# A change to a kernel

A Trainium2 kernel in raw Bass. Each change is traced through the code before it is run; then its result is given, and at the end why.

## The inputs

The reference program's inputs, by name, type and shape:

~~~text
x: float32 [8, 256, 128]
ctx_1024: float32 [8, 64, 128]
mask_1x1xSxS2_fk1: float32 [1, 1, 256, 64]
mask_BxSxS2_bk1: bool [8, 256, 64]
L0_xattn_wq: float32 [128, 128]
L0_xattn_bq: float32 [128]
L0_xattn_wk: float32 [128, 128]
L0_xattn_bk: float32 [128]
L0_xattn_wv: float32 [128, 128]
L0_xattn_bv: float32 [128]
L0_xattn_wo: float32 [128, 128]
L0_xattn_bo: float32 [128]
L0_ffn_n1_w: float32 [128]
L0_ffn_n2_w: float32 [128]
L0_ffn_wq: float32 [128, 128]
L0_ffn_wk: float32 [128, 128]
L0_ffn_wv: float32 [128, 128]
L0_ffn_wo: float32 [128, 128]
L0_ffn_qn_w: float32 [8]
L0_ffn_kn_w: float32 [8]
L0_ffn_gate_w: float32 [4, 128]
L0_ffn_e0_up: float32 [256, 128]
L0_ffn_e0_down: float32 [128, 256]
L0_ffn_e1_w1: float32 [256, 128]
L0_ffn_e1_w2: float32 [256, 128]
L0_ffn_e1_down: float32 [128, 256]
L0_ffn_e2_l1: float32 [256, 128]
L0_ffn_e2_l2: float32 [256, 256]
L0_ffn_e2_l3: float32 [256, 256]
L0_ffn_e2_l4: float32 [128, 256]
L0_ffn_e3_down: float32 [128, 128]
L0_ffn_e3_up: float32 [256, 128]
L0_ffn_e3_out: float32 [128, 256]
L1_xattn_wq: float32 [16, 128, 64]
L1_xattn_bq: float32 [16, 64]
L1_xattn_wk: float32 [16, 128, 64]
L1_xattn_bk: float32 [16, 64]
L1_xattn_wv: float32 [16, 128, 64]
L1_xattn_bv: float32 [16, 64]
L1_xattn_wo: float32 [1024, 128]
L1_xattn_bo: float32 [128]
L1_ffn_gate_w: float32 [128, 8]
L1_ffn_w1: float32 [8, 128, 512]
L1_ffn_w3: float32 [8, 128, 512]
L1_ffn_w2: float32 [8, 512, 128]
L2_xattn_Wq: float32 [128, 128]
L2_xattn_bq: float32 [128]
L2_xattn_Wk: float32 [128, 128]
L2_xattn_bk: float32 [128]
L2_xattn_Wv: float32 [128, 128]
L2_xattn_bv: float32 [128]
L2_xattn_Wo: float32 [128, 128]
L2_xattn_bo: float32 [128]
L2_ffn_Wg: float32 [8, 128]
L2_ffn_W1: float32 [8, 256, 128]
L2_ffn_W2: float32 [8, 256, 128]
L2_ffn_W3: float32 [8, 128, 256]
L3_xattn_w_cq: float32 [128]
L3_xattn_b_cq: float32 []
L3_xattn_w_c: float32 [128]
L3_xattn_b_c: float32 []
L3_xattn_w_q: float32 [128]
L3_xattn_b_q: float32 []
L3_xattn_W_l: float32 [128, 512]
L3_xattn_b_l: float32 [128]
L3_ffn_gate_w: float32 [64, 128]
L3_ffn_gate_bias: float32 [64]
L3_ffn_eg_w: float32 [64, 64, 128]
L3_ffn_eu_w: float32 [64, 64, 128]
L3_ffn_ed_w: float32 [64, 128, 64]
L3_ffn_sg_w: float32 [128, 128]
L3_ffn_su_w: float32 [128, 128]
L3_ffn_sd_w: float32 [128, 128]
~~~

## The kernel

This version passes the check below. Parts that the changes do not touch are left out, as marked.

~~~python
from contextlib import ExitStack
import concourse.bass as bass
from concourse import mybir
F32 = mybir.dt.float32
BF16 = mybir.dt.bfloat16
U8 = mybir.dt.uint8
ALU = mybir.AluOpType
ACT = mybir.ActivationFunctionType
X = mybir.AxisListType.X
P = 128
B, S, D = 8, 256, 128
KEYS = 64
TILES = B * S // P
TPB = S // P
HEADS = 16
HD = D // HEADS
# ... lines 17 to 22 stand in the diff
        eng.wait_ge(sem, value)
def ds(i, n):
    return bass.ds(i * n, n)
class Memory:
    def __init__(self, nc, stack, tag=""):
        self.nc, self.stack, self.tag = nc, stack, tag
    def sb(self, name, shape, dt=F32):
        return self.stack.enter_context(self.nc.sbuf_tensor(self.tag + name, shape, dt))
    def ps(self, name, cols=512):
        return self.stack.enter_context(self.nc.psum_tensor(self.tag + name, [P, cols], F32))
    def sem(self, name):
        handle = self.stack.enter_context(self.nc.semaphore(self.tag + name))
        if self.tag:
            SPENT.append(handle.num)
        return handle
SPENT = []
def clear_spent(nc):
    with nc.Block() as block:
        @block.gpsimd
        def _(pool):
            nums = sorted(set(SPENT))
            while nums:
                n = 1
                while n < len(nums) and nums[n] == nums[0] + n:
                    n += 1
# ... lines 48 to 150 stand in the diff
        step(t, t, t // TPB)
    with eng.Fori(1, TILES // 4) as i:
        for r in range(4):
            step(i * 4 + r, r, i * 2 + r // TPB)
    for t in range(TILES, TILES + lags):
        step(t, t % 4, t // TPB)
def live(t, lag):
    return not isinstance(t, int) or 0 <= t - lag < TILES
def project_small(nc, tag, w, zT, ctx2T, ident, qT_all, kT_all, v2_all):
    with ExitStack() as stack:
# ... lines 161 to 164 left out
        q_done, q_out, k_done, v_done = m.sem("q_done"), m.sem("q_out"), m.sem("k_done"), m.sem("v_done")
        block = stack.enter_context(nc.Block())
        @block.tensor
        def _(pe):
# ... lines 169 to 175 left out
            for g in range(GROUPS):
                if g >= 2:
                    pe.wait_ge(q_out, g - 1)
                nc.tensor.matmul(pq[g % 2][:, :], w["wq"][:, :], zT[:, g * 512:(g + 1) * 512],
                                 start=True, stop=True).then_inc(q_done, 1)
        @block.scalar
        def _(act):
            act.wait_ge(k_done, 1)
            nc.scalar.activation(kT_all[:, :], pk[:, :], ACT.Identity, bias=w["bk"][:, 0:1])
            for g in range(GROUPS):
                act.wait_ge(q_done, g + 1)
                nc.scalar.activation(qT_all[:, g * 512:(g + 1) * 512], pq[g % 2][:, :], ACT.Identity,
                                     bias=w["bq"][:, 0:1]).then_inc(q_out, 1)
        @block.vector
        def _(dve):
# ... lines 191 to 197 stand in the diff
        kbd = [m.sb(f"kbd{i}", [P, HEADS, KEYS]) for i in range(2)]
        NA = D + HEADS
# ... lines 200 to 204 left out
        on = [m.sb(f"on{i}", [P, D]) for i in range(2)]
        onT = [m.sb(f"onT{i}", [P, P]) for i in range(2)]
        ps_s = [m.ps(f"ps_s{i}", 1024) for i in range(2)]
# ... lines 208 to 218 stand in the diff
                if not live(t, 0):
                    return
                if r % 2 == 0:
                    b2 = r // 2
                    wait(pool, s_done, t - 2)
                    nc.gpsimd.tensor_tensor(kbd[b2][:, :, :],
                                            kT_all[:, ds(b, KEYS)].unsqueeze(1).broadcast_to([P, HEADS, KEYS]),
                                            headmask.unsqueeze(2).broadcast_to([P, HEADS, KEYS]), ALU.mult)\
# ... lines 227 to 232 stand in the diff
            def step(t, r, b):
                p = r % 2
                if live(t, 0):
                    pe.wait_ge(q_ready, t + 1)
                    if r % 2 == 0:
                        pe.wait_ge(k_ready, b + 1)
                    wait(pe, s_used if neg is not None else sub_done, t - 1)
# ... lines 240 to 298 left out
        def _(dve):
# ... lines 300 to 302 left out
            for i in range(2):
                for half in range(2):
                    rows = slice(64 * half, 64 * half + 64)
                    for j in range(8):
                        c = j * NA + D + 2 * j + half
                        last = nc.vector.memset(vaug[i][rows, c:c + 1], 1.0)
            last.then_inc(zeroed, 1)
            def step(t, r, b):
# ... lines 311 to 316 stand in the diff
                    dve.wait_ge(s_done, t + 1)
                    wait(dve, t_done, t - 1)
                    s3 = ps_s[p][:, :].rearrange("p (h k) -> p h k", k=KEYS)
                    if neg is not None:
                        tile = neg[:, bass.ds(t, 1), :] if neg.shape[1] == TILES else neg[:, r % 2:r % 2 + 1, :]
                        nc.vector.scalar_tensor_tensor(out=sm[p][:, :, :], in0=s3, scalar=scale,
                                                       in1=tile.broadcast_to([P, HEADS, KEYS]),
                                                       op0=ALU.mult, op1=ALU.add).then_inc(s_used, 1)
# ... lines 325 to 341 left out
def project_wide(nc, tag, w, ctxT, kT_all, vT_all):
    with ExitStack() as stack:
# ... lines 344 to 346 left out
        block = stack.enter_context(nc.Block())
        @block.tensor
        def _(pe):
            n = 0
            for name in ("wk", "wv"):
                for j in range(8):
                    if n >= 4:
                        pe.wait_ge(out, n - 3)
                    nc.tensor.matmul(pb[n % 4][:, :], w[name][:, j * P:(j + 1) * P], ctxT[:, :],
                                     start=True, stop=True).then_inc(done, 1)
                    n += 1
        @block.scalar
        def _(act):
            n = 0
            for bias, dst in (("bk", kT_all), ("bv", vT_all)):
                for j in range(8):
                    act.wait_ge(done, n + 1)
# ... lines 364 to 370 stand in the diff
        qT = [m.sb(f"qT{i}", [P, 8, P]) for i in range(2)]
        kbd = [m.sb(f"kbd{i}", [P, 8, 2, KEYS]) for i in range(2)]
# ... lines 373 to 378 left out
        ps_q = m.ps("ps_q", 1024)
        ps_s = m.ps("ps_s", 1024)
# ... lines 381 to 391 stand in the diff
            for i in range(2):
# ... lines 393 to 398 stand in the diff
                    nc.gpsimd.tensor_tensor(tile, tile, den[r % 2][:, :].unsqueeze(2)
                                            .broadcast_to([P, HEADS, KEYS]), ALU.mult).then_inc(p_ready, 1)
            rotate(pool, step)
        @block.tensor
        def _(pe):
            def step(t, r, b):
                p = r % 2
                if live(t, 0):
                    wait(pe, qT_ready, t)
# ... lines 408 to 484 left out
        def _(dve):
            def step(t, r, b):
# ... lines 487 to 493 left out
                if live(t, 2):
# ... lines 495 to 498 left out
                    nc.vector.reciprocal(den[p][:, :], den[p][:, :]).then_inc(den_ready, 1)
                if live(t, 1):
                    dve.wait_ge(s_done, t)
                    wait(dve, t_done, t - 4)
# ... lines 503 to 505 left out
                    nc.vector.tensor_tensor(sm[(r - 1) % 4][:, :, :], s3,
                                            mx[1 - p][:, :].unsqueeze(2).broadcast_to([P, HEADS, KEYS]), ALU.subtract)\
# ... lines 508 to 513 stand in the diff
def project_self(nc, tag, w, zT, ident, qT_all, kT_all, v_all, eps_tile):
    with ExitStack() as stack:
        m = Memory(nc, stack, tag)
        zs = [m.sb(f"zs{i}", [P, P]) for i in range(2)]
        qk = m.sb("qk", [P, TILES, 2 * D])
        sq = [m.sb(f"sq{i}", [P, 2 * D]) for i in range(2)]
        ms = m.sb("ms", [P, TILES, 2 * HEADS])
        ps_p = [m.ps(f"ps_p{i}") for i in range(2)]
        ps_t = [m.ps(f"ps_t{i}") for i in range(2)]
        (z_ready, p_done, sq_ready, ms_ready, root_ready, n_ready, t_done, t_used) = (m.sem(n) for n in (
            "z_ready", "p_done", "sq_ready", "ms_ready", "root_ready", "n_ready", "t_done", "t_used"))
        block = stack.enter_context(nc.Block())
        msf = ms[:, :, :].rearrange("p a b -> p (a b)")
        @block.gpsimd
        def _(pool):
            with pool.Fori(0, TILES // 2) as i:
                for r in range(2):
                    t = i * 2 + r
                    pool.wait_ge(p_done, i * 2)
                    nc.gpsimd.tensor_copy(zs[r][:, :], zT[:, ds(t, P)]).then_inc(z_ready, 1)
# ... lines 534 to 551 left out
        def _(act):
            with act.Fori(0, TILES // 2) as i:
                for r in range(2):
                    t = i * 2 + r
                    act.wait_ge(p_done, t + 1)
                    act.wait_ge(ms_ready, i * 2)
                    nc.scalar.activation(sq[r][:, :], ps_p[r][:, 0:2 * D], ACT.Square).then_inc(sq_ready, 1)
            act.wait_ge(ms_ready, TILES)
            nc.scalar.activation(msf, msf, ACT.Sqrt, bias=eps_tile, scale=1.0 / HD).then_inc(root_ready, 1)
# ... lines 561 to 583 left out
    scale = float(HD) ** -0.5
# ... lines 585 to 596 left out
        on = m.sb("on", [P, D])
        onT = m.sb("onT", [P, P])
        ps_s = [m.ps(f"ps_s{i}") for i in range(2)]
        ps_t = [m.ps(f"ps_t{i}") for i in range(2)]
# ... lines 601 to 606 left out
        block = stack.enter_context(nc.Block())
# ... lines 608 to 762 left out
def attend_two_way(nc, tag, x, w, zT, ctxT, ctx_nat, ident, ones):
    with ExitStack() as stack:
# ... lines 765 to 770 left out
        zs = [m.sb(f"zs{i}", [P, S]) for i in two]
# ... lines 772 to 776 left out
        row = [m.sb(f"row{i}", [1, S]) for i in two]
        one = [m.sb(f"one{i}", [1, 2]) for i in two]
        c2q = [m.sb(f"c2q{i}", [P, S]) for i in two]
        prod = [m.sb(f"prod{i}", [P, S]) for i in two]
        tmp = [m.sb(f"tmp{i}", [P, S]) for i in two]
        q2c = [m.sb(f"q2c{i}", [P, 1]) for i in two]
        w14 = [m.sb(f"w14{i}", [P, D]) for i in two]
        ps_s = [m.ps(f"ps_s{i}") for i in two]
        ps_a = [m.ps(f"ps_a{i}") for i in two]
# ... lines 786 to 804 stand in the diff
            nc.tensor.matmul(ps_q[:, :], wq_bc[:, :], ctxT[:, :], start=True, stop=True).then_inc(qrow_done, 1)
            pe.wait_ge(set_up, 1)
            with pe.Fori(0, B // 2) as i:
                for r in two:
# ... lines 809 to 812 left out
                    last.then_inc(s_done, 1)
# ... lines 814 to 851 left out
        def _(dve):
# ... lines 853 to 863 left out
            with dve.Fori(0, B // 2) as i:
# ... lines 865 to 891 left out
                for r in two:
# ... lines 893 to 897 left out
                    nc.vector.tensor_scalar(row[r][:, :], row[r][:, :], one[r][:, 1:2], None, ALU.mult)\
                        .then_inc(row_ready, 1)
                for r in two:
                    dve.wait_ge(c2q_ready, i * 2 + r + 1)
                    nc.vector.tensor_tensor(tmp[r][:, :], zs[r][:, :], ps_c[r][:, S:2 * S], ALU.mult)
                    dve.drain()
                    nc.vector.reduce_sum(q2c[r][:, :], tmp[r][:, :], X)
                    dve.drain()
# ... lines 906 to 911 stand in the diff
                    nc.vector.tensor_tensor(xs, xs, ps_s[r][:, S:2 * S].rearrange("p (j d) -> p j d", d=D), ALU.add)\
                        .then_inc(x_done, 1)
def top2_gates(nc, m, dve, act_sem, dve_sem, L, e, G, E, rank, eps):
    sh = [P, TILES, E]
    sel, pick = m.sb("g_sel", sh), m.sb("g_pick", sh)
    rest, key = m.sb("g_rest", sh), m.sb("g_key", sh)
# ... lines 918 to 955 left out
def experts_gated(nc, tag, x, zT, L, rank, E, NF, w1, w3, w2):
    U = 2 * GROUPS * NF
    K = 2 * GROUPS
    with ExitStack() as stack:
# ... lines 960 to 965 left out
        G = m.sb("G", [P, TILES, E])
# ... lines 967 to 974 left out
        block = stack.enter_context(nc.Block())
        @block.sync
        def _(sp):
            def load(p, e):
                for dst, src in ((W1[e][:, :], w1), (W3[e][:, :], w3),
                                 (W2[e][:, :, :].rearrange("p a b -> p (a b)"), w2)):
                    sp.dma_start(dst, src[bass.ds(p * 2 + e, 1)].rearrange("a p n -> p (a n)"))\
                        .then_inc(w_loaded[e], 16)
            for e in range(2):
                load(0, e)
            with sp.Fori(1, E // 2) as p:
                for e in range(2):
                    sp.wait_ge(down_done, p * K - K + (e + 1) * GROUPS)
                    load(p, e)
# ... lines 989 to 1019 left out
        def _(act):
            act.wait_ge(logits_shifted, 1)
            e_flat = gate_exp[:, :, :].rearrange("p a b -> p (a b)")
            nc.scalar.activation(e_flat, e_flat, ACT.Exp).then_inc(gates_exp, 1)
            with act.Fori(0, E // 2) as p:
                for u in range(U):
                    act.wait_ge(up_done, p * 2 * U + 2 * u + 1)
                    if u >= 2:
                        act.wait_ge(h_ready, p * U + u - 1)
                    nc.scalar.activation(s[u % 2][:, :], ps_a[u % 2][:, :], ACT.Silu).then_inc(s_ready, 1)
# ... lines 1030 to 1054 left out
def experts_mixed(nc, tag, x, x2, w, zT, L, rank):
# ... lines 1056 to 1063 left out
    with ExitStack() as stack:
        m = Memory(nc, stack, tag)
        h = {n: m.sb("h_" + n, [P, 512]) for n in ACT_OPS + ("m0", "m1")}
        G = m.sb("G", [P, TILES, 4])
# ... lines 1068 to 1073 left out
        block = stack.enter_context(nc.Block())
# ... lines 1075 to 1113 left out
        def _(act):
            act.wait_ge(logits_shifted, 1)
            e_flat = gate_exp[:, :, :].rearrange("p a b -> p (a b)")
            nc.scalar.activation(e_flat, e_flat, ACT.Exp).then_inc(gates_exp, 1)
            with act.Fori(0, GROUPS) as g:
                for name in ACT_OPS:
                    act.wait_ge(block_done, g * len(HID) + HID.index(name) + 1)
                    gate = name[0] == "g"
                    nc.scalar.activation(h[name][:, :], bank[name][:, :], ACT.Tanh if gate else ACT.Gelu,
                                         scale=0.5 if gate else 1.0).then_inc(act_done, 1)
# ... lines 1124 to 1146 left out
def experts_many(nc, tag, x, zT, L, bias, eg, eu, ed, ident):
    E, W, GRP = 64, 64, 8
    ALL = E + 2
    CE = 6
# ... lines 1151 to 1154 left out
    with ExitStack() as stack:
        m = Memory(nc, stack, tag)
        zs = m.sb("zs", [P, P])
# ... lines 1158 to 1160 left out
        G = m.sb("G", [P, TILES, ALL])
# ... lines 1162 to 1169 left out
        ps_t = m.ps("ps_t")
# ... lines 1171 to 1175 left out
        block = stack.enter_context(nc.Block())
# ... lines 1177 to 1298 left out
def arrive(nc, sem, value):
    with nc.Block() as block:
        @block.sync
        def _(sp):
            sp.wait_ge(sem, value)
def build(nc, A, out, stages=99):
    with ExitStack() as top:
        m = Memory(nc, top)
        x = m.sb("x", [P, TILES, D])
        zT = m.sb("zT", [P, TILES * P])
        ident = m.sb("ident", [P, P])
# ... lines 1310 to 1316 stand in the diff
        ctx_nat = m.sb("ctx_nat", [KEYS, B, D])
        small2 = {n: m.sb("L2" + n, sh) for n, sh in (
            ("wq", [P, D]), ("wk", [P, D]), ("wv", [P, D]), ("wo", [P, D]), ("bq", [P, 1]), ("bk", [P, 1]),
            ("bv", [P, D]), ("bo", [P, D]))}
        two_way = {n: m.sb("L3" + n, sh) for n, sh in (
            ("w_cq", [P, 1]), ("w_c", [P, 1]), ("w_q", [P, 1]), ("b_cq", [P, 1]), ("b_c", [P, 1]), ("b_q", [P, 1]),
            ("wl", [P, 4, D]), ("b_l", [P, D]))}
# ... lines 1324 to 1333 stand in the diff
            ("wqkv", [P, 3 * D]), ("wo", [P, D]), ("qn", [P, 1]), ("kn", [P, 1]), ("n1", [P, 1]), ("n2", [P, 1]),
            ("gate", [P, 4]), ("e0_up", [P, 1, 256]), ("e0_down", [P, 2, D]), ("e1_w1", [P, 1, 256]),
# ... lines 1336 to 1338 left out
        small0 = {n: me.sb("L0" + n, sh) for n, sh in (
            ("wq", [P, D]), ("wk", [P, D]), ("wv", [P, D]), ("wo", [P, D]), ("bq", [P, 1]), ("bk", [P, 1]),
            ("bv", [P, D]), ("bo", [P, D]))}
        wide1 = {n: me.sb("L1" + n, sh) for n, sh in (
            ("wq", [P, 1024]), ("wk", [P, 1024]), ("wv", [P, 1024]), ("wo", [P, 8, D]), ("bq", [P, 8]), ("bk", [P, 8]),
            ("bv", [P, 8]), ("bo", [P, D]))}
        gate1 = me.sb("gate1", [P, 8])
        mask0 = me.sb("mask0", [P, TPB, KEYS])
        mask1 = me.sb("mask1", [P, TILES, KEYS], U8)
        neg1 = me.sb("neg1", [P, TILES, KEYS], BF16)
# ... lines 1349 to 1411 stand in the diff
                @block.sync
# ... lines 1413 to 1450 stand in the diff
        eg, eu = m.sb("eg", [P, 66 * 64]), m.sb("eu", [P, 66 * 64])
        ed = m.sb("ed", [P, 33, D])
        if stages >= 5:
# ... lines 1454 to 1480 stand in the diff
    import numpy as np
    c = lambda a: np.ascontiguousarray(a)
    rows = lambda v: c(np.broadcast_to(v.reshape(1, -1), (P, v.size)))
# ... lines 1484 to 1486 left out
    a = {"x": f["x"].reshape(-1, D), "ctx": f["ctx_1024"].reshape(-1, D),
# ... lines 1488 to 1491 left out
         "rank": np.tile(np.arange(8, 0, -1, dtype=np.float32), (P, 1)),
# ... lines 1493 to 1541 left out
~~~

## The check

Each version is built for the chip and then run in the instruction-level simulator with its race detector on. The run must end, and the outputs must be finite and agree with the reference within bounds. A version can fail by a data race, a semaphore race, a deadlock, NaN or inf, wrong values, a read of memory that it has not written, or a refusal by the build. The simulator fills memory that was never written with NaN and refuses most reads of bytes that still belong to an earlier tile.

## Change 1, to the kernel above

~~~diff
--- before.py
+++ after.py
@@ -17,6 +17,7 @@
 GROUP = 4
 GROUPS = TILES // GROUP
 BIG = 1.0e30
+EPS_LN, EPS_RMS = 1.0e-5, 1.1920929e-07
 KEEP = 32
 def wait(eng, sem, value):
     if not isinstance(value, int) or value > 0:
@@ -48,103 +49,119 @@
                 pool.sem_clear(range(nums[0], nums[0] + n))
                 nums = nums[n:]
     SPENT.clear()
-def normalise(nc, tag, src, ident, eps, center, out_natural=None, out_T=None, channel_scale=None,
-              gate_w=None, logits=None, eps_tile=None, after=None):
+def normalise(nc, tag, src, ident, root, out_T, center=True, second=None, out_natural=None, channel_scale=1.0,
+              gate_w=None, logits=None, arrived=None, ident_loaded=None, then=None, loads=None):
+    HALF = TILES // 2
     with ExitStack() as stack:
         m = Memory(nc, stack, tag)
         stats = m.sb("stats", [P, TILES, 6])
-        tmp = m.sb("tmp", [P, 5, TILES])
-        var = m.sb("var", [P, TILES])
-        std = m.sb("std", [P, TILES])
-        rstd = m.sb("rstd", [P, TILES])
-        zn = m.sb("zn", [P, GROUP, D])
-        zs = m.sb("zs", [P, GROUP * P])
-        ps_t = m.ps("ps_t")
-        ps_g = m.ps("ps_g")
-        var_ready, std_ready = m.sem("var_ready"), m.sem("std_ready")
+        sum2, dif, ssq, mean, dif2, var, std, rstd, std2, rstd2 = (m.sb(n, [P, TILES]) for n in (
+            "sum2", "dif", "ssq", "mean", "dif2", "var", "std", "rstd", "std2", "rstd2"))
+        scratch = m.sb("scratch", [P, 1])
+        zn = [m.sb(f"zn{i}", [P, GROUP, D]) for i in range(2)]
+        ps_t = [m.ps(f"ps_t{i}") for i in range(2)]
+        E = gate_w.shape[1] if gate_w is not None else 0
+        ps_g = m.ps("ps_g", max(512, TILES * E)) if gate_w is not None else None
+        var_ready, std_ready, rstd2_ready = m.sem("var_ready"), m.sem("std_ready"), m.sem("rstd2_ready")
         normed, turned = m.sem("normed"), m.sem("turned")
-        evacuated, logits_done, logits_out = m.sem("evacuated"), m.sem("logits_done"), m.sem("logits_out")
+        evacuated, logits_done = m.sem("evacuated"), m.sem("logits_done")
         block = stack.enter_context(nc.Block())
-        E = gate_w.shape[1] if gate_w is not None else 0
-        sum2, dif, ssq, mean, dif2 = (tmp[:, k, :] for k in range(5))
+        if loads is not None:
+            block.sync(loads)
         @block.vector
         def _(dve):
-            with dve.Fori(0, TILES) as t:
-                nc.vector.bn_stats(stats[:, bass.ds(t, 1), :].rearrange("p a b -> p (a b)"),
-                                   src[:, bass.ds(t, 1), :].rearrange("p a b -> p (a b)"))
-            dve.drain()
-            nc.vector.tensor_tensor(sum2, stats[:, :, 1], stats[:, :, 4], ALU.add)
-            nc.vector.tensor_tensor(dif, stats[:, :, 1], stats[:, :, 4], ALU.subtract)
-            nc.vector.tensor_tensor(ssq, stats[:, :, 2], stats[:, :, 5], ALU.add)
-            dve.drain()
-            nc.vector.tensor_scalar(mean, sum2, 0.5, None, ALU.mult)
-            nc.vector.scalar_tensor_tensor(out=dif2, in0=dif, scalar=0.25, in1=dif, op0=ALU.mult, op1=ALU.mult)
-            dve.drain()
-            last = nc.vector.scalar_tensor_tensor(out=var[:, :], in0=ssq, scalar=1.0 / D, in1=dif2,
-                                                  op0=ALU.mult, op1=ALU.add)
-            if not center:
+            for half in range(2):
+                h = slice(half * HALF, (half + 1) * HALF)
+                for t in range(half * HALF, (half + 1) * HALF):
+                    if arrived is not None and t % GROUP == 0:
+                        dve.wait_ge(arrived[t // GROUP], 16)
+                    nc.vector.bn_stats(stats[:, t, :], src[:, t, :])
                 dve.drain()
-                nc.vector.tensor_tensor(dif2, mean, mean, ALU.mult)
+                nc.vector.tensor_tensor(sum2[:, h], stats[:, h, 1], stats[:, h, 4], ALU.add)
+                nc.vector.tensor_tensor(dif[:, h], stats[:, h, 1], stats[:, h, 4], ALU.subtract)
+                nc.vector.tensor_tensor(ssq[:, h], stats[:, h, 2], stats[:, h, 5], ALU.add)
                 dve.drain()
-                last = nc.vector.tensor_tensor(var[:, :], var[:, :], dif2, ALU.add)
-            last.then_inc(var_ready, 1)
-            dve.wait_ge(std_ready, 1)
-            nc.vector.reciprocal(rstd[:, :], std[:, :])
-            dve.drain()
-            with dve.Fori(0, GROUPS) as g:
-                if out_T is not None:
-                    dve.wait_ge(turned, g)
+                nc.vector.tensor_scalar(mean[:, h], sum2[:, h], 0.5, None, ALU.mult)
+                nc.vector.scalar_tensor_tensor(out=dif2[:, h], in0=dif[:, h], scalar=0.25, in1=dif[:, h],
+                                               op0=ALU.mult, op1=ALU.mult)
+                dve.drain()
+                last = nc.vector.scalar_tensor_tensor(out=var[:, h], in0=ssq[:, h], scalar=1.0 / D, in1=dif2[:, h],
+                                                      op0=ALU.mult, op1=ALU.add)
+                if not center:
+                    dve.drain()
+                    nc.vector.tensor_tensor(dif2[:, h], mean[:, h], mean[:, h], ALU.mult)
+                    dve.drain()
+                    last = nc.vector.tensor_tensor(var[:, h], var[:, h], dif2[:, h], ALU.add)
+                last.then_inc(var_ready, 1)
+            for g in range(GROUPS):
+                if g % 2 == 0:
+                    half = g // 2
+                    h = slice(half * HALF, (half + 1) * HALF)
+                    dve.wait_ge(std_ready, half + 1)
+                    nc.vector.reciprocal(rstd[:, h], std[:, h])
+                    if out_natural is not None:
+                        nc.vector.reciprocal(rstd2[:, h], std2[:, h]).then_inc(rstd2_ready, 1)
+                    dve.drain()
+                if g >= 2:
+                    dve.wait_ge(turned, g - 1)
                 for j in range(GROUP):
                     t = g * GROUP + j
-                    one = bass.ds(t, 1)
-                    row = src[:, one, :].rearrange("p a b -> p (a b)")
-                    dst = zn[:, j, :] if out_T is not None else out_natural[:, one, :].rearrange("p a b -> p (a b)")
                     if center:
-                        last = nc.vector.tensor_scalar(dst, row, mean[:, one], rstd[:, one],
-                                                       ALU.subtract, ALU.mult)
+                        last = nc.vector.tensor_scalar(zn[g % 2][:, j, :], src[:, t, :], mean[:, t:t + 1],
+                                                       rstd[:, t:t + 1], ALU.subtract, ALU.mult)
                     else:
-                        last = nc.vector.tensor_scalar(dst, row, rstd[:, one], None, ALU.mult)
+                        last = nc.vector.tensor_scalar(zn[g % 2][:, j, :], src[:, t, :], rstd[:, t:t + 1], None,
+                                                       ALU.mult)
                 last.then_inc(normed, 1)
-                if gate_w is not None:
-                    dve.wait_ge(logits_done, g + 1)
-                    nc.vector.tensor_copy(logits[:, bass.ds(g * GROUP, GROUP), :],
-                                          ps_g[:, 0:GROUP * E].rearrange("p (a b) -> p a b", b=E))\
-                        .then_inc(logits_out, 1)
+            if gate_w is not None:
+                dve.wait_ge(logits_done, 1)
+                nc.vector.tensor_copy(logits[:, :, :], ps_g[:, 0:TILES * E].rearrange("p (a b) -> p a b", b=E))
         @block.scalar
         def _(act):
-            act.wait_ge(var_ready, 1)
-            nc.scalar.activation(std[:, :], var[:, :], ACT.Sqrt, bias=eps_tile).then_inc(std_ready, 1)
-            scale = 1.0 if channel_scale is None else channel_scale
-            if out_T is not None:
-                with act.Fori(0, GROUPS) as g:
-                    act.wait_ge(turned, g + 1)
-                    if gate_w is not None:
-                        act.wait_ge(logits_done, g)
-                        nc.scalar.activation(zs[:, :], ps_t[:, :], ACT.Copy, scale=scale)
-                    nc.scalar.activation(out_T[:, ds(g, GROUP * P)], ps_t[:, :], ACT.Copy, scale=scale)\
-                        .then_inc(evacuated, 1)
-        if out_T is not None:
-            @block.tensor
-            def _(pe):
-                with pe.Fori(0, GROUPS) as g:
-                    pe.wait_ge(normed, g + 1)
-                    pe.wait_ge(evacuated, g)
-                    for j in range(GROUP):
-                        last = nc.tensor.transpose(ps_t[:, j * P:(j + 1) * P], zn[:, j, :], ident)
-                    last.then_inc(turned, 1)
-                    if gate_w is not None:
-                        pe.wait_ge(evacuated, g + 1)
-                        pe.wait_ge(logits_out, g)
-                        for j in range(GROUP):
-                            last = nc.tensor.matmul(ps_g[:, j * E:(j + 1) * E], zs[:, j * P:(j + 1) * P],
-                                                    gate_w[:, :], start=True, stop=True)
-                        last.then_inc(logits_done, 1)
-        if after is not None:
+            nc.scalar.activation(scratch[:, :], root[1], ACT.Sqrt)
+            for half in range(2):
+                h = slice(half * HALF, (half + 1) * HALF)
+                act.wait_ge(var_ready, half + 1)
+                last = nc.scalar.activation(std[:, h], var[:, h], ACT.Sqrt, scale=root[0], bias=root[1])
+                if out_natural is not None:
+                    last = nc.scalar.activation(std2[:, h], var[:, h], ACT.Sqrt, scale=second[0], bias=second[1])
+                last.then_inc(std_ready, 1)
+            for g in range(GROUPS):
+                act.wait_ge(turned, g + 1)
+                nc.scalar.activation(out_T[:, g * 512:(g + 1) * 512], ps_t[g % 2][:, :], ACT.Copy, scale=channel_scale)\
+                    .then_inc(evacuated, 1)
+            if then is not None:
+                act.drain()
+                nc.scalar.activation(scratch[:, :], root[1], then)
+        @block.tensor
+        def _(pe):
+            def router(g):
+                pe.wait_ge(evacuated, g + 1)
+                for t in range(g * GROUP, (g + 1) * GROUP):
+                    last = nc.tensor.matmul(ps_g[:, t * E:(t + 1) * E], out_T[:, t * P:(t + 1) * P],
+                                            gate_w[:, :], start=True, stop=True)
+                return last
+            if ident_loaded is not None:
+                pe.wait_ge(ident_loaded, 16)
+            for g in range(GROUPS):
+                pe.wait_ge(normed, g + 1)
+                if g >= 2:
+                    pe.wait_ge(evacuated, g - 1)
+                for j in range(GROUP):
+                    last = nc.tensor.transpose(ps_t[g % 2][:, j * P:(j + 1) * P], zn[g % 2][:, j, :], ident)
+                last.then_inc(turned, 1)
+                if gate_w is not None and g > 0:
+                    router(g - 1)
+            if gate_w is not None:
+                router(GROUPS - 1).then_inc(logits_done, 1)
+        if out_natural is not None:
             @block.gpsimd
             def _(pool):
-                pool.wait_ge(normed, GROUPS)
-                x3, row = after
-                nc.gpsimd.tensor_tensor(x3, x3, row.unsqueeze(1).broadcast_to([P, TILES, D]), ALU.add)
+                for t in range(TILES):
+                    if t % HALF == 0:
+                        pool.wait_ge(rstd2_ready, t // HALF + 1)
+                    nc.gpsimd.tensor_scalar(out_natural[:, t, :], src[:, t, :], mean[:, t:t + 1],
+                                            rstd2[:, t:t + 1], ALU.subtract, ALU.mult)
 LAGS = 4
 def rotate(eng, step, lags=LAGS):
     for t in range(4):
@@ -191,7 +208,7 @@
             dve.wait_ge(v_done, 1)
             nc.vector.tensor_tensor(v2_all[:, :, :], pv[:, :].rearrange("p (b d) -> p b d", d=D),
                                     w["bv"][:, :].unsqueeze(1).broadcast_to([P, B, D]), ALU.add)
-def attend_small(nc, tag, x, w, qT_all, kT_all, v2_all, ident, headmask, scale, neg=None):
+def attend_small(nc, tag, x, w, qT_all, kT_all, v2_all, ident, headmask, scale, neg=None, loads=None):
     with ExitStack() as stack:
         m = Memory(nc, stack, tag)
         qs = [m.sb(f"qs{i}", [P, P]) for i in range(2)]
@@ -208,11 +225,13 @@
         ps_t = m.ps("ps_t", 1024)
         ps_o = m.ps("ps_o")
         ps_w = m.ps("ps_w")
-        (k_ready, v_ready, q_ready, s_done, s_used, sub_done, p_ready, t_done, pT_ready, o_done, on_ready,
+        (bias_added, k_ready, v_ready, q_ready, s_done, s_used, sub_done, p_ready, t_done, pT_ready, o_done, on_ready,
          ot_done, onT_ready, w_done, x_done, zeroed) = (m.sem(n) for n in (
-             "k_ready", "v_ready", "q_ready", "s_done", "s_used", "sub_done", "p_ready", "t_done", "pT_ready", "o_done",
+             "bias_added", "k_ready", "v_ready", "q_ready", "s_done", "s_used", "sub_done", "p_ready", "t_done", "pT_ready", "o_done",
              "on_ready", "ot_done", "onT_ready", "w_done", "x_done", "zeroed"))
         block = stack.enter_context(nc.Block())
+        if loads is not None:
+            block.sync(loads)
         @block.gpsimd
         def _(pool):
             def step(t, r, b):
@@ -227,6 +246,8 @@
                         .then_inc(k_ready, 1)
                 wait(pool, s_done, t - 1)
                 nc.gpsimd.tensor_copy(qs[r % 2][:, :], qT_all[:, ds(t, P)]).then_inc(q_ready, 1)
+                row = x[:, bass.ds(t, 1), :].rearrange("p a b -> p (a b)")
+                nc.gpsimd.tensor_tensor(row, row, w["bo"][:, :], ALU.add).then_inc(bias_added, 1)
             rotate(pool, step, 0)
         @block.tensor
         def _(pe):
@@ -311,6 +332,7 @@
                 p = r % 2
                 if live(t, 4):
                     dve.wait_ge(w_done, t - 3)
+                    dve.wait_ge(bias_added, t - 3)
                     row = x[:, bass.ds(t - 4, 1), :].rearrange("p a b -> p (a b)")
                     nc.vector.tensor_tensor(row, row, ps_w[:, 0:P], ALU.add).then_inc(x_done, 1)
                 if live(t, 0):
@@ -364,7 +386,7 @@
                     nc.scalar.activation(dst[:, j, :], pb[n % 4][:, :], ACT.Identity,
                                          bias=w[bias][:, j:j + 1]).then_inc(out, 1)
                     n += 1
-def attend_wide(nc, tag, x, w, zT, kT_all, vT_all, ident, neg, ident_b):
+def attend_wide(nc, tag, x, w, zT, kT_all, vT_all, ident, neg, ident_b, loads=None):
     scale = 0.125
     with ExitStack() as stack:
         m = Memory(nc, stack, tag)
@@ -381,11 +403,13 @@
         ps_t = m.ps("ps_t", 1024)
         ps_v = m.ps("ps_v", 512)
         ps_o = m.ps("ps_o", 512)
-        (zeroed, k_ready, v_ready, vw_done, vw_ready, q_done, qT_ready, s_done, sub_done, exp_done,
+        (bias_added, zeroed, k_ready, v_ready, vw_done, vw_ready, q_done, qT_ready, s_done, sub_done, exp_done,
          den_ready, p_ready, t_done, pT_ready, o_done, x_done) = (m.sem(n) for n in (
-             "zeroed", "k_ready", "v_ready", "vw_done", "vw_ready", "q_done", "qT_ready", "s_done",
+             "bias_added", "zeroed", "k_ready", "v_ready", "vw_done", "vw_ready", "q_done", "qT_ready", "s_done",
              "sub_done", "exp_done", "den_ready", "p_ready", "t_done", "pT_ready", "o_done", "x_done"))
         block = stack.enter_context(nc.Block())
+        if loads is not None:
+            block.sync(loads)
         @block.gpsimd
         def _(pool):
             nc.gpsimd.memset(vbd[:, :, :, :], 0.0)
@@ -393,6 +417,9 @@
                 last = nc.gpsimd.memset(kbd[i][:, :, :, :], 0.0)
             last.then_inc(zeroed, 1)
             def step(t, r, b):
+                if live(t, 0):
+                    row = x[:, bass.ds(t, 1), :].rearrange("p a b -> p (a b)")
+                    nc.gpsimd.tensor_tensor(row, row, w["bo"][:, :], ALU.add).then_inc(bias_added, 1)
                 if live(t, 2):
                     pool.wait_ge(den_ready, t - 1)
                     tile = sm[(r - 2) % 4][:, :, :]
@@ -508,6 +535,7 @@
                         .then_inc(sub_done, 1)
                 if live(t, 4):
                     dve.wait_ge(o_done, t - 3)
+                    dve.wait_ge(bias_added, t - 3)
                     row = x[:, bass.ds(t - 4, 1), :].rearrange("p a b -> p (a b)")
                     nc.vector.tensor_tensor(row, row, ps_o[:, 0:D], ALU.add).then_inc(x_done, 1)
             rotate(dve, step)
@@ -786,19 +814,25 @@
         ps_c = [m.ps(f"ps_c{i}") for i in two]
         ps_q = m.ps("ps_q")
         (wq_ready, qrow_done, set_up, slots_ready, s_done, sub_done, exp_done, a_ready, a_turned, aT_ready,
-         row_sub, row_exp, row_ready, c_done, c2q_ready, ready, o_done, x_done) = (m.sem(n) for n in (
+         row_sub, row_exp, row_ready, c_done, c2q_ready, ready, o_done, x_done, bias_added) = (m.sem(n) for n in (
              "wq_ready", "qrow_done", "set_up", "slots_ready", "s_done", "sub_done", "exp_done", "a_ready",
              "a_turned", "aT_ready", "row_sub", "row_exp", "row_ready", "c_done", "c2q_ready", "ready",
-             "o_done", "x_done"))
+             "o_done", "x_done", "bias_added"))
         block = stack.enter_context(nc.Block())
         @block.gpsimd
         def _(pool):
+            def bias(i):
+                for t in range(2 * TPB):
+                    row = x[:, bass.ds(i * 2 * TPB + t, 1), :].rearrange("p a b -> p (a b)")
+                    last = nc.gpsimd.tensor_tensor(row, row, w["b_l"][:, :], ALU.add)
+                last.then_inc(bias_added, 1)
             with pool.Fori(0, B // 2) as i:
                 pool.wait_ge(x_done, i * 2)
                 for r in two:
                     nc.gpsimd.tensor_copy(zs[r][:, :], zT[:, ds(i * 2 + r, S)])
                     nc.gpsimd.tensor_copy(cn[r][:, :], ctx_nat[:, bass.ds(i * 2 + r, 1), :]
                                           .rearrange("p a b -> p (a b)")).then_inc(slots_ready, 1)
+                bias(i)
         @block.tensor
         def _(pe):
             pe.wait_ge(wq_ready, 1)
@@ -906,6 +940,7 @@
                     nc.vector.scalar_tensor_tensor(out=w14[r][:, :], in0=w["wl"][:, 3, :], scalar=q2c[r][:, 0:1],
                                                    in1=w["wl"][:, 0, :], op0=ALU.mult, op1=ALU.add)
                     nc.vector.tensor_tensor(prod[r][:, :], zs[r][:, :], c2q[r][:, :], ALU.mult).then_inc(ready, 1)
+                dve.wait_ge(bias_added, i + 1)
                 for r in two:
                     dve.wait_ge(o_done, i * 2 + r + 1)
                     xs = x[:, bass.ds((i * 2 + r) * TPB, TPB), :]
@@ -1310,7 +1345,7 @@
         headmask = m.sb("headmask", [P, HEADS])
         rank = m.sb("rank", [P, 8])
         ones = m.sb("ones", [1, P])
-        eps = m.sb("eps", [P, 2])
+        eps = m.sb("eps", [P, 3])
         logits = {E: m.sb(f"logits{E}", [P, TILES, E]) for E in (4, 8, 64)}
         ctxT = m.sb("ctxT", [P, B * KEYS])
         ctx2T = m.sb("ctx2T", [P, B, 2, KEYS])
@@ -1324,10 +1359,12 @@
         gate2 = m.sb("gate2", [P, 8])
         gate3 = m.sb("gate3", [P, 64])
         bias3 = m.sb("bias3", [P, 64])
-        x_loaded, consts_loaded, early_loaded, late_loaded = (m.sem(n) for n in (
-            "x_loaded", "consts_loaded", "early_loaded", "late_loaded"))
-        stored = m.sem("stored")
-        eps_ln, eps_rms = eps[:, 0:1], eps[:, 1:2]
+        x_loaded = [m.sem(f"x_loaded{g}") for g in range(GROUPS)]
+        ident_loaded, first_loaded, soon_loaded, later_loaded = (m.sem(n) for n in (
+            "ident_loaded", "first_loaded", "soon_loaded", "later_loaded"))
+        many_loaded, stored = m.sem("many_loaded"), m.sem("stored")
+        root_ln, root_rms = (1.0, eps[:, 0:1]), (1.0, eps[:, 1:2])
+        root_both = (1.0 + EPS_RMS, eps[:, 2:3])
         early = ExitStack()
         me = Memory(nc, early)
         self_w = {n: me.sb("L0f" + n, sh) for n, sh in (
@@ -1349,63 +1386,37 @@
         causal = me.sb("causal", [P, P])
         causal_b = me.sb("causal_b", [P, P], BF16)
         ident_b = me.sb("ident_b", [P, P], BF16)
-        with ExitStack() as stack:
-            ms = Memory(nc, stack, "su_")
-            ctx_rows = ms.sb("ctx_rows", [P, B * KEYS // P, D])
-            ps_c = ms.ps("ps_c")
-            turned, made = ms.sem("turned"), ms.sem("made")
-            block = stack.enter_context(nc.Block())
-            n_const = []
+        whole = lambda tile: tile[tuple(slice(None) for _ in tile.shape)]
+        ctx_rows = me.sb("ctx_rows", [P, B * KEYS // P, D])
+        first = [(ctx_rows, A["ctx"].rearrange("(t p) d -> p t d", p=P)),
+                 (headmask, A["headmask"]), (mask0, A["mask0"].rearrange("(t p) k -> p t k", p=P))]
+        first += [(t, A["L0" + k]) for k, t in small0.items()]
+        first += [(causal, A["causal"]), (rank, A["rank"]), (mask1, A["mask1"].rearrange("(t p) k -> p t k", p=P)),
+                  (ctx_nat, A["ctx"].rearrange("(b k) d -> k b d", k=KEYS))]
+        soon = [(t, A["L0f" + k]) for k, t in self_w.items()] + [(t, A["L1" + k]) for k, t in wide1.items()]
+        soon += [(gate1, A["gate1"])]
+        later = [(t, A["L2" + k]) for k, t in small2.items()] + [(t, A["L3" + k]) for k, t in two_way.items()]
+        later += [(gate2, A["gate2"]), (gate3, A["gate3"]), (bias3, A["bias3"])]
+        with nc.Block() as block:
             @block.sync
             def _(sp):
-                sp.dma_start(x[:, :, :], A["x"].rearrange("(t p) d -> p t d", p=P)).then_inc(x_loaded, 16)
-                for dst, name in ((self_w, "L0f"), (wide1, "L1")):
-                    for key, tile in dst.items():
-                        sp.dma_start(tile[tuple(slice(None) for _ in tile.shape)], A[name + key])\
-                            .then_inc(early_loaded, 16)
-                sp.dma_start(gate1[:, :], A["gate1"]).then_inc(early_loaded, 16)
-                for dst, name in ((small2, "L2"), (two_way, "L3")):
-                    for key, tile in dst.items():
-                        sp.dma_start(tile[tuple(slice(None) for _ in tile.shape)], A[name + key])\
-                            .then_inc(late_loaded, 16)
-                for tile, key in ((gate2, "gate2"), (gate3, "gate3"), (bias3, "bias3")):
-                    sp.dma_start(tile[:, :], A[key]).then_inc(late_loaded, 16)
-            @block.scalar
-            def _(act):
-                loads = [(ctx_rows[:, :, :], A["ctx"].rearrange("(t p) d -> p t d", p=P)),
-                         (ctx_nat[:, :, :], A["ctx"].rearrange("(b k) d -> k b d", k=KEYS)),
-                         (ident[:, :], A["ident"]), (headmask[:, :], A["headmask"]), (rank[:, :], A["rank"]),
-                         (causal[:, :], A["causal"]), (mask0[:, :, :], A["mask0"].rearrange("(t p) k -> p t k", p=P)),
-                         (mask1[:, :, :], A["mask1"].rearrange("(t p) k -> p t k", p=P))]
-                loads += [(t[tuple(slice(None) for _ in t.shape)], A["L0" + k]) for k, t in small0.items()]
-                for dst, src in loads:
-                    act.dma_start(dst, src).then_inc(consts_loaded, 16)
-                n_const.append(16 * len(loads))
-            @block.tensor
-            def _(pe):
-                pe.wait_ge(consts_loaded, n_const[0])
-                for i in range(B * KEYS // P):
-                    last = nc.tensor.transpose(ps_c[:, i * P:(i + 1) * P], ctx_rows[:, i, :], ident[:, :])
-                last.then_inc(turned, 1)
+                for g in range(GROUPS):
+                    tiles = slice(g * GROUP, (g + 1) * GROUP)
+                    sp.dma_start(x[:, tiles, :], A["x"].rearrange("(t p) d -> p t d", p=P)[:, tiles, :])\
+                        .then_inc(x_loaded[g], 16)
+                    if g == 0:
+                        sp.dma_start(ident[:, :], A["ident"]).then_inc(ident_loaded, 16)
             @block.vector
             def _(dve):
-                nc.vector.memset(eps[:, 0:1], 1.0e-5)
-                nc.vector.memset(eps[:, 1:2], 1.1920929e-07)
+                nc.vector.memset(eps[:, 0:1], EPS_LN)
+                nc.vector.memset(eps[:, 1:2], EPS_RMS)
+                nc.vector.memset(eps[:, 2:3], EPS_LN * EPS_RMS)
                 nc.vector.memset(ones[:, :], 1.0)
-                dve.wait_ge(consts_loaded, n_const[0])
-                nc.vector.tensor_copy(ident_b[:, :], ident[:, :])
-                nc.vector.tensor_scalar(causal_b[:, :], causal[:, :], BIG, -BIG, ALU.mult, ALU.add)
-                nc.vector.tensor_scalar(mask0[:, :, :], mask0[:, :, :], -1.0e9, None, ALU.mult)
-                nc.vector.tensor_scalar(neg1[:, :, :], mask1[:, :, :], BIG, -BIG, ALU.mult, ALU.add)
-                dve.wait_ge(turned, 1)
-                nc.vector.tensor_copy(ctxT[:, :], ps_c[:, :])
-                for i in range(2):
-                    nc.vector.tensor_copy(ctx2T[:, :, i, :], ps_c[:, :].rearrange("p (b k) -> p b k", k=KEYS))
-            @block.gpsimd
-            def _(pool):
-                pool.wait_ge(x_loaded, 16)
-        n_early = 16 * (len(self_w) + len(wide1) + 1)
-        n_late = 16 * (len(small2) + len(two_way) + 3)
+        def load(tiles, loaded):
+            def program(sp):
+                for tile, src in tiles:
+                    sp.dma_start(whole(tile), src).then_inc(loaded, 16)
+            return program
         idn, hm = ident[:, :], headmask[:, :]
         def finish():
             with nc.Block() as block:
@@ -1413,38 +1424,66 @@
                 def _(sp):
                     sp.dma_start(out.rearrange("(t p) d -> p t d", p=P), x[:, :, :]).then_inc(stored, 16)
                     sp.wait_ge(stored, 16)
-        normalise(nc, "n0_", x, idn, 1e-5, True, out_T=zT, eps_tile=eps_ln, after=(x[:, :, :], small0["bo"][:, :]))
+        normalise(nc, "n0_", x, idn, root_ln, zT, arrived=x_loaded, ident_loaded=ident_loaded, then=ACT.Exp,
+                  loads=load(first, first_loaded))
+        with ExitStack() as stack:
+            ms = Memory(nc, stack, "su_")
+            ps_c = ms.ps("ps_c")
+            turned, masked, copied = ms.sem("turned"), ms.sem("masked"), ms.sem("copied")
+            block = stack.enter_context(nc.Block())
+            @block.tensor
+            def _(pe):
+                pe.wait_ge(first_loaded, 16 * len(first))
+                for i in range(B * KEYS // P):
+                    last = nc.tensor.transpose(ps_c[:, i * P:(i + 1) * P], ctx_rows[:, i, :], idn)
+                last.then_inc(turned, 1)
+            @block.scalar
+            def _(act):
+                act.wait_ge(turned, 1)
+                for i in range(2):
+                    nc.scalar.activation(ctx2T[:, :, i, :], ps_c[:, :].rearrange("p (b k) -> p b k", k=KEYS), ACT.Copy)
+                act.drain()
+                nc.scalar.activation(ctxT[:, :].rearrange("p (b k) -> p b k", k=KEYS), ctx2T[:, :, 0, :], ACT.Copy)
+            @block.vector
+            def _(dve):
+                dve.wait_ge(first_loaded, 16 * len(first))
+                nc.vector.tensor_scalar(mask0[:, :, :], mask0[:, :, :], -1.0e9, None, ALU.mult)
+                nc.vector.tensor_copy(ident_b[:, :], ident[:, :])
+                nc.vector.tensor_scalar(causal_b[:, :], causal[:, :], BIG, -BIG, ALU.mult, ALU.add)
+                nc.vector.tensor_scalar(neg1[:, :, :], mask1[:, :, :], BIG, -BIG, ALU.mult, ALU.add)
         with ExitStack() as stack:
             ml = Memory(nc, stack, "a0_")
             qT_all, kT_all, v2_all = ml.sb("qT", [P, TILES * P]), ml.sb("kT", [P, B * KEYS]), ml.sb("v2", [P, B, D])
             project_small(nc, "p0_", small0, zT, ctx2T, idn, qT_all, kT_all, v2_all)
-            attend_small(nc, "t0_", x, small0, qT_all, kT_all, v2_all, idn, hm, HD ** -0.5, neg=mask0)
+            attend_small(nc, "t0_", x, small0, qT_all, kT_all, v2_all, idn, hm, HD ** -0.5, neg=mask0,
+                         loads=load(soon, soon_loaded))
         if stages >= 2:
-            arrive(nc, early_loaded, n_early)
             with ExitStack() as stack:
                 ml = Memory(nc, stack, "f0_")
                 x2 = ml.sb("x2", [P, TILES, D])
-                normalise(nc, "n1_", x, idn, 1e-5, True, out_natural=x2, eps_tile=eps_ln)
-                normalise(nc, "n2_", x2, idn, 1e-7, False, out_T=zT, eps_tile=eps_rms, channel_scale=self_w["n1"][:, 0:1])
+                arrive(nc, soon_loaded, 16 * len(soon))
+                normalise(nc, "n1_", x, idn, root_both, zT, second=root_ln, out_natural=x2,
+                          channel_scale=self_w["n1"][:, 0:1])
                 with ExitStack() as inner:
                     mi = Memory(nc, inner, "s0_")
                     qT_all, kT_all = mi.sb("qT", [P, TILES * P]), mi.sb("kT", [P, TILES * P])
                     v_all = mi.sb("v", [P, TILES, D])
-                    project_self(nc, "q0_", self_w, zT, idn, qT_all, kT_all, v_all, eps_rms)
+                    project_self(nc, "q0_", self_w, zT, idn, qT_all, kT_all, v_all, eps[:, 1:2])
                     attend_self(nc, "u0_", x2, self_w, qT_all, kT_all, v_all, idn, hm, causal_b[:, :], ident_b[:, :])
-                normalise(nc, "n3_", x2, idn, 1e-7, False, out_T=zT, eps_tile=eps_rms, channel_scale=self_w["n2"][:, 0:1],
-                          gate_w=self_w["gate"], logits=logits[4])
+                normalise(nc, "n3_", x2, idn, root_rms, zT, center=False, channel_scale=self_w["n2"][:, 0:1],
+                          gate_w=self_w["gate"], logits=logits[4], then=ACT.Exp)
                 experts_mixed(nc, "e0_", x, x2, self_w, zT, logits[4], rank)
         clear_spent(nc)
         if stages >= 3:
-            normalise(nc, "n4_", x, idn, 1e-5, True, out_T=zT, eps_tile=eps_ln, after=(x[:, :, :], wide1["bo"][:, :]))
+            normalise(nc, "n4_", x, idn, root_ln, zT, then=ACT.Exp)
             with ExitStack() as stack:
                 ml = Memory(nc, stack, "a1_")
                 kT_all, vT_all = ml.sb("kT", [P, 8, B * KEYS]), ml.sb("vT", [P, 8, B * KEYS])
                 project_wide(nc, "p1_", wide1, ctxT, kT_all, vT_all)
-                attend_wide(nc, "t1_", x, wide1, zT, kT_all, vT_all, idn, neg1, ident_b[:, :])
+                attend_wide(nc, "t1_", x, wide1, zT, kT_all, vT_all, idn, neg1, ident_b[:, :],
+                            loads=load(later, later_loaded))
         if stages >= 4:
-            normalise(nc, "n5_", x, idn, 1e-5, True, out_T=zT, eps_tile=eps_ln, gate_w=gate1, logits=logits[8])
+            normalise(nc, "n5_", x, idn, root_ln, zT, gate_w=gate1, logits=logits[8], then=ACT.Exp)
             experts_gated(nc, "e1_", x, zT, logits[8], rank, 8, 4, A["L1w1"], A["L1w3"], A["L1w2"])
         early.close()
         clear_spent(nc)
@@ -1454,27 +1493,27 @@
             with nc.Block() as block:
                 @block.sync
                 def _(sp):
-                    sp.wait_ge(late_loaded, n_late)
+                    sp.wait_ge(later_loaded, 16 * len(later))
                     for dst, src in ((eg[:, 0:4096], "L3eg"), (eg[:, 4096:], "L3sg"), (eu[:, 0:4096], "L3eu"),
                                      (eu[:, 4096:], "L3su"),
                                      (ed[:, 0:32, :].rearrange("p a b -> p (a b)"), "L3ed"), (ed[:, 32, :], "L3sd")):
-                        sp.dma_start(dst, A[src]).then_inc(late_loaded, 16)
-            normalise(nc, "n6_", x, idn, 1e-5, True, out_T=zT, eps_tile=eps_ln, after=(x[:, :, :], small2["bo"][:, :]))
+                        sp.dma_start(dst, A[src]).then_inc(many_loaded, 16)
+            normalise(nc, "n6_", x, idn, root_ln, zT, then=ACT.Exp)
             with ExitStack() as stack:
                 ml = Memory(nc, stack, "a2_")
                 qT_all, kT_all, v2_all = ml.sb("qT", [P, TILES * P]), ml.sb("kT", [P, B * KEYS]), ml.sb("v2", [P, B, D])
                 project_small(nc, "p2_", small2, zT, ctx2T, idn, qT_all, kT_all, v2_all)
                 attend_small(nc, "t2_", x, small2, qT_all, kT_all, v2_all, idn, hm, HD ** -0.5)
         if stages >= 6:
-            normalise(nc, "n7_", x, idn, 1e-5, True, out_T=zT, eps_tile=eps_ln, gate_w=gate2, logits=logits[8])
+            normalise(nc, "n7_", x, idn, root_ln, zT, gate_w=gate2, logits=logits[8], then=ACT.Exp)
             experts_gated(nc, "e2_", x, zT, logits[8], rank, 8, 2, A["L2w1"], A["L2w3"], A["L2w2"])
         clear_spent(nc)
         if stages >= 7:
-            normalise(nc, "n8_", x, idn, 1e-5, True, out_T=zT, eps_tile=eps_ln, after=(x[:, :, :], two_way["b_l"][:, :]))
+            normalise(nc, "n8_", x, idn, root_ln, zT, then=ACT.Exp)
             attend_two_way(nc, "t3_", x, two_way, zT, ctxT, ctx_nat, idn, ones[:, :])
         if stages >= 8:
-            arrive(nc, late_loaded, n_late + 6 * 16)
-            normalise(nc, "n9_", x, idn, 1e-5, True, out_T=zT, eps_tile=eps_ln, gate_w=gate3, logits=logits[64])
+            arrive(nc, many_loaded, 6 * 16)
+            normalise(nc, "n9_", x, idn, root_ln, zT, gate_w=gate3, logits=logits[64], then=ACT.Sigmoid)
             experts_many(nc, "e3_", x, zT, logits[64], bias3[:, :], eg, eu, ed, idn)
         finish()
 def lay_out(i):
~~~

### Trace

1. Hunks in order.
   - Constants `EPS_LN`, `EPS_RMS`.
   - `normalise` rewritten: halves for statistics, two `zn`, two `ps_t`, `ps_g` up to 1024 columns, `rstd2_ready`, optional `arrived`, `ident_loaded`, `then`, `loads`; `after` and `zs` dropped.
   - `attend_small`: `bias_added`, a GpSimd add of `w["bo"]` into `x`, optional `loads`.
   - `attend_wide`: the same.
   - `attend_two_way`: `bias(i)` with `w["b_l"]`, and a DVE wait.
   - `eps` grows to three columns; load semaphores are split; `root_*` pairs appear.
   - Setup block replaced by a short one plus `su_` after `n0_`; `ctx_rows` moves to `early`.
   - Stage calls changed: `n1_`/`n2_` merged, `later_loaded` and `many_loaded` waits.

2. `normalise` statistics. TILES = 16, HALF = 8. Half 0 runs `bn_stats` for t = 0..7, half 1 for 8..15; columns are disjoint. Each dependent group has `dve.drain()` before it: stats to `sum2/dif/ssq`, to `mean/dif2`, to `var`. With `center=False`, `dif2` is rewritten after a drain and `var` updated after another. `var_ready` becomes 1, then 2; ACT waits `half + 1`. In `n1_`, `std_ready` rides on `std2`, issued after `std`. Is `std` complete by then? The Trainium skill (PSUM) calls the ScalarE queue strict FIFO, and the increment sits on the later instruction of that queue. It closes.

3. `normalise` slots. g = 0: wait `std_ready >= 1`, reciprocal of columns 0..7, drain, four writes to `zn[0]`, `normed` = 1. g = 1: `zn[1]`. g = 2: wait `std_ready >= 2`, then `turned >= 1`, so the transposes of g = 0 have read `zn[0]`. g = 3: `turned >= 2`. PE at g = 2 waits `evacuated >= 1` before `ps_t[0]`, g = 3 waits 2. Every bank handover is covered. DVE's first half needs nothing from PE, so no cycle appears.

4. Router. At g = 1 PE calls `router(0)`, waiting `evacuated >= 1`; the last call waits 4. ACT's evacuations need only `turned`, incremented before each router call, so PE cannot block itself. For E = 64, `ps_g` has 1024 columns; tile t occupies t*64..t*64+63, and tile 8 starts at 512, so no matmul crosses a bank. Each has `start=True` and no accumulation follows, so clearing neighbours' bits keeps their data. Could DVE collide with PE in `ps_g`? It waits `logits_done >= 1`, which only the sixteenth matmul raises. Matmuls complete in program order by the skill's TensorE page.

5. GpSimd `out_natural`. It reads `src`, `mean`, `rstd2` in SBUF, so there is no PSUM operand. `pool.wait_ge(rstd2_ready, t // HALF + 1)` gives 1 for t < 8 and 2 after; the increment is on the reciprocal of that half, and `mean` is drained well earlier on DVE. Two pointer scalars share F32. Only pool writes `x2` here.

6. Is the merged norm right? x2 = (x−m)/sqrt(v+a). Its mean square is v/(v+a), so the second division gives (x−m)/sqrt(v + r(v+a)) = (x−m)/sqrt((1+r)v + ra). `root_both` is scale `1.0 + EPS_RMS` and bias column 2 = `EPS_LN * EPS_RMS`. Exact algebra. `n3_` keeps column 1.

7. Scratch activations read `root[1]`, an `eps` column written in the preceding block. `act.drain()` separates the `then` write from earlier work. Exp and Sigmoid of tiny positive numbers are finite; Sqrt of 1.2e-12 too.

8. First loads. `x_loaded[g]` gets 16 once each; DVE waits at t = 0, 4, 8, 12, so all four groups arrive inside `n0_`. `ident_loaded` is waited for by PE there. Later readers of `x` and `ident` come in later blocks, behind engines that made those waits.

9. `first` holds 3 + 8 + 4 = 15 DMAs, total 240; both PE and DVE in `su_` wait for `16 * len(first)`. The list covers ctx_rows, headmask, mask0, small0, causal, rank, mask1 and ctx_nat; with ident that is the whole old list. ACT takes `ps_c` after `turned`, writes both `ctx2T` copies, drains, then reads copy 0 for `ctxT`. DVE does not touch `ps_c` any more. `masked` and `copied` go unused, which is harmless.

10. `soon` is issued in `t0_` and awaited by `arrive(...)` before `n1_`, which uses `self_w`; `wide1` and `gate1` come later still. `later` has 8 + 8 + 3 = 19 DMAs, issued in `t1_`; the sync block of stage 5 waits 304 before `n6_`. `many_loaded` gets 6*16 and stage 8 waits 96. All these semaphores come from untagged `m`, so `clear_spent` never touches them, even with `later` in flight. Each wait is for the full total, so no partial count can satisfy one.

11. `attend_small` bias. Pool step t adds to row t and raises `bias_added` to t+1. DVE for row t−4 waits `t - 3`: t = 4 needs 1, t = 10 needs 7, t = 19 needs 16; pool reaches 16 at t = 15. `rotate(pool, step, 0)` covers all 16 rows. Could the bias change what is normalised? `zT` is already complete in a previous block, so no.

12. `attend_wide` bias. The add sits in `live(t, 0)`, before `den_ready` waits, and tail steps 16..19 skip it. Can DVE starve? For row t−4 it needs pool to have begun step t−4, which requires only `den_ready >= t - 6`, produced by DVE at step t−5. No cycle.

13. `attend_two_way`. `bias(i)` covers rows 4i..4i+3; four trips cover 16. The increment is only on the last add. Can an earlier row be unfinished on some core? Each core takes instructions in order and completion needs all eight cores, per the skill's GPSIMD page, so earlier shares are done too. DVE waits `i + 1` before adding into rows 4i+2r and the next. The pool's `x_done >= 2i` wait concerns earlier trips only.

14. Space. `ctx_rows` adds 2 KiB to `early`; `zn` doubling replaces `zs`. PSUM in `normalise` is at most four banks. The SBUF total cannot be formed from what is printed, and growth is small.

15. Weighing. No fault was found. The riskiest new access is the GpSimd read-modify-write of `x` beside DVE's, closed by `dve.wait_ge(bias_added, t - 3)` and, in the two-way block, `dve.wait_ge(bias_added, i + 1)`. Residual doubt lies in left-out lines and the unsummed space. The forecast is a pass.

Verdict before the run: it passes the check (chance of passing: 80 in 100).

### Result

The version passed the check.

## Why change 1 passed

A near version failed with a semaphore race:

~~~text
SemaphoreRace: DVE (I-97) waits for semaphore $100 x_loaded >= 16, which can be met by SP (I-52) (incremented it to 16) and also by SP (I-56) (incremented it to 64): on hardware the wait may pass after either.
~~~

From that version to this one:

~~~diff
--- before.py
+++ after.py
@@ -75,5 +75,5 @@
                 for t in range(half * HALF, (half + 1) * HALF):
                     if arrived is not None and t % GROUP == 0:
-                        dve.wait_ge(arrived, 16 * (t // GROUP + 1))
+                        dve.wait_ge(arrived[t // GROUP], 16)
                     nc.vector.bn_stats(stats[:, t, :], src[:, t, :])
                 dve.drain()
@@ -1360,6 +1360,7 @@
         gate3 = m.sb("gate3", [P, 64])
         bias3 = m.sb("bias3", [P, 64])
-        x_loaded, ident_loaded, first_loaded, soon_loaded, later_loaded = (m.sem(n) for n in (
-            "x_loaded", "ident_loaded", "first_loaded", "soon_loaded", "later_loaded"))
+        x_loaded = [m.sem(f"x_loaded{g}") for g in range(GROUPS)]
+        ident_loaded, first_loaded, soon_loaded, later_loaded = (m.sem(n) for n in (
+            "ident_loaded", "first_loaded", "soon_loaded", "later_loaded"))
         many_loaded, stored = m.sem("many_loaded"), m.sem("stored")
         root_ln, root_rms = (1.0, eps[:, 0:1]), (1.0, eps[:, 1:2])
@@ -1403,5 +1404,5 @@
                     tiles = slice(g * GROUP, (g + 1) * GROUP)
                     sp.dma_start(x[:, tiles, :], A["x"].rearrange("(t p) d -> p t d", p=P)[:, tiles, :])\
-                        .then_inc(x_loaded, 16)
+                        .then_inc(x_loaded[g], 16)
                     if g == 0:
                         sp.dma_start(ident[:, :], A["ident"]).then_inc(ident_loaded, 16)
~~~

The easiest place to break is the split load of `x`. Where one DMA used to load all of `x`, four now do, one per group of four tiles, and DVE starts `bn_stats` on group 0 while later groups may still be in flight. Each group has its own semaphore: `.then_inc(x_loaded[g], 16)` is the only increment of that handle, and `dve.wait_ge(arrived[t // GROUP], 16)` waits for the full 16 of that one DMA. So only the DMA that fills tiles 4g to 4g+3 can meet the wait.

The near version put all four on one `x_loaded` and waited `16 * (t // GROUP + 1)`: 16, 32, 48, 64. The message says the wait for 16 can be met by I-52 (which brought it to 16) and by I-56 (which brought it to 64). Those are likely the first and last of the four `x` loads, since four times 16 is 64.

The deciding rule is on the Trainium skill's DMA page: a DMA's 16 is a sum of separate engine completions, so increments of later DMAs in flight can fill the count before an earlier one has landed; it asks for one semaphore per in-flight slot. The checker's message agrees. The 15 loads on `first_loaded` may share a semaphore because the waits are for all 240. Neither version's behaviour on a chip was run.

The trace in hindsight. Step 8 decided it: "`x_loaded[g]` gets 16 once each", with waits at t = 0, 4, 8, 12. It did not say why four semaphores are needed. Step 10 supplied the matching reason for the shared ones, that a wait for the full total cannot be met by a partial count; recounted, 15 loads give 240 and 19 give 304. Step 15 ranked the GpSimd add into `x` as riskiest, while the near version broke on the load instead. The pass settles, for the simulator, the bias handovers of steps 11 to 13 and the SBUF total that step 14 could not form from the printed lines.

To carry over. When one load is split into several DMAs that are waited for one at a time, check that each has its own semaphore; a shared one is safe when the wait is for the total of all of them, or when every increment that a wait does not count is ordered after that wait or after the increments that it counts.
